# A change to a kernel

A Trainium2 kernel in raw Bass. Each change is traced through the code before it is run; then its result is given, and at the end why.

## The inputs

From the reference program:

~~~python
kernel_name = 'mk_conv_preact_d4_conv_nhwc1024_f3d105'
~~~

The reference program's inputs, by name, type and shape:

~~~text
x: float32 [4, 16, 16, 1024]
L0_conv_Wq: float32 [1024, 1024]
L0_conv_Wk: float32 [1024, 256]
L0_conv_Wv: float32 [1024, 256]
L0_conv_q_gamma: float32 [1024]
L0_conv_q_beta: float32 [1024]
L0_conv_q_mean: float32 [1024]
L0_conv_q_var: float32 [1024]
L0_conv_v_gamma: float32 [256]
L0_conv_v_beta: float32 [256]
L0_conv_v_mean: float32 [256]
L0_conv_v_var: float32 [256]
L0_conv_rel_pos_emb: float32 [31, 31, 256, 1]
L1_conv_Wq_lb: float32 [8, 64, 1024]
L1_conv_Wk_lb: float32 [8, 64, 1024]
L1_conv_Wv_lb: float32 [8, 64, 1024]
L1_conv_Wq_la: float32 [8, 64, 1024]
L1_conv_Wk_la: float32 [8, 64, 1024]
L1_conv_Wv_la: float32 [8, 64, 1024]
L1_conv_Wo: float32 [1024, 1024]
L2_conv_qkv_w: float32 [1024, 3072]
L2_conv_qkv_b: float32 [3072]
L2_conv_proj_w: float32 [1024, 1024]
L2_conv_proj_b: float32 [1024]
L2_conv_rel_pos_h: float32 [111, 64]
L2_conv_rel_pos_w: float32 [55, 64]
L3_conv_filters: float32 [3, 3, 1, 1]
L3_conv_core0: float32 [32, 4]
L3_conv_core1: float32 [64, 64]
L3_conv_core2: float32 [64, 64]
L3_conv_core3: float32 [4, 32]
L3_conv_bias: float32 [1024]
~~~

## The kernel

This version passes the check below. Parts that the changes do not touch are left out, as marked.

~~~python
from contextlib import ExitStack
import numpy as np
import concourse.bass as bass
from concourse import mybir
F32 = mybir.dt.float32
F32R = mybir.dt.float32r
BF16 = mybir.dt.bfloat16
ALU = mybir.AluOpType
ACT = mybir.ActivationFunctionType
AX = mybir.AxisListType.X
P = 128
B = 4
SIDE = 16
N = SIDE * SIDE
T = B * N
C = 1024
CK = C // P
HALF = 512
PAIRS = 8
# ... lines 20 to 29 left out
STAGES = ((1, 0), (1, 1), (2, 0), (2, 1))
ITEMS = len(STAGES) * PAIRS
SLOTS0 = 24
Q_BLOCKS = (0, 2, 4, 6, 1, 3, 5, 7)
# ... lines 34 to 40 left out
    def up(self, ins, k=1):
# ... lines 42 to 44 left out
def build(nc, A, out):
    outer = ExitStack()
    with outer:
        names = [0]
        def sem(name):
            names[0] += 1
            return outer.enter_context(nc.semaphore(f"{name}_{names[0]}"))
# ... lines 52 to 54 left out
        PS = outer.enter_context(nc.psum_tensor("PS", [P, 8, HALF], F32))
        xT = sb(outer, "xT", [P, CK, T])
        sb(outer, "apart0", [P, 264])
        XB = sb(outer, "XB", [P, 2, 2, CK, HALF], F32R)
        xb_at = nc.sbuf_base - 4 * 4 * CK * HALF
        sb(outer, "apart1", [P, 248])
        ident = sb(outer, "ident", [P, P])
        identb = sb(outer, "identb", [P, P], BF16)
        maskb = sb(outer, "maskb", [P, 2, P], BF16)
        bn = sb(outer, "bn", [P, 40])
        bias = sb(outer, "bias", [P, 40])
# ... lines 66 to 81 left out
        def carve(at, shape, dt=F32, base=arena_at):
# ... lines 83 to 88 left out
        ET = carve(20480, [P, 2, 961])
# ... lines 90 to 99 left out
        def half_blocks():
            at, n = {}, HB0
# ... lines 102 to 106 left out
            for layer in (1, 2):
                put(*((layer, kind, 0, half) for half in range(2) for kind in "VQ"))
                for j in range(PAIRS):
# ... lines 110 to 116 left out
                    if j in (PAIRS // 2 - 1, PAIRS - 1):
                        second = j // (PAIRS // 2)
                        for o in range(CK):
                            halves = ((0, 1) if not second else ("again0", "again1")) if layer == 1 else (second,)
# ... lines 121 to 123 left out
        block_at = half_blocks()
        sources = [None] * CK + [CK + 2 * n + half for n in Q_BLOCKS for half in range(2)]
        slots = {}
        def take(key, layer, kind, number, halves=range(2)):
# ... lines 128 to 148 stand in the diff
            earlier = [k for k in range(n) if slot_of[k] == slot]
            slot_of.append(slot)
            turn_of.append(len(earlier) + 1)
# ... lines 152 to 156 left out
        def w_load(sp, n):
# ... lines 158 to 163 left out
            half, cols = n // 4, slice((n % 4) * P, (n % 4) * P + P)
            of_v = A["w"][0:4].rearrange("(h b) p n -> h p b n", h=2)[half][:, :, cols]
            of_k = A["w"][4:8].rearrange("(b h) p n -> h p b n", h=2)[half][:, :, cols]
            for i, src in enumerate((of_v, of_k)):
                dst = raw[:, 2 * P * i:2 * P * i + 2 * P].rearrange("p (b n) -> p b n", b=2)
                sp.dma_start(dst, src).then_inc(w_landed[s], 16)
        def w_split(pool, n):
            raw, hi, lo = w_slot(n)
# ... lines 172 to 176 left out
            pool.tensor_tensor(lo, raw, hi.bitcast(F32), ALU.subtract).then_inc(w_ready, 1)
# ... lines 178 to 181 left out
        class Norm:
            def __init__(self, batches):
# ... lines 184 to 193 left out
                self.lo = [sem(f"xl_ready{h}") for h in range(2)]
# ... lines 195 to 199 left out
            def aggregate(self, chunks, stats):
                nc.vector.wait_ge(self.stats, stats)
                for c in chunks:
                    for k in range(c * B, c * B + B):
                        last = nc.vector.bn_aggr(mv[:, :, k], bst[:, k, :])
                last.then_inc(self.aggr, len(chunks))
            def group_stats(self, i):
                nc.vector.wait_ge(self.aggr, self.batches[i][1])
                group_moments(self.step, self.steps)
# ... lines 209 to 293 left out
            def aggregate(self, t, chunks, stats):
                nc.vector.wait_ge(self.stats, 2 * CK * t + stats)
                for c in chunks:
                    for k in (2 * c, 2 * c + 1):
                        last = nc.vector.bn_aggr(mv[:, :, k], bst[:, k, :])
                last.then_inc(self.aggr, len(chunks))
            def group_stats(self, t):
                nc.vector.wait_ge(self.aggr, CK * (t + 1))
                group_moments(self.step, self.steps)
# ... lines 303 to 336 left out
        norm = HalfNorm()
        first_layer = layer0(nc, A, outer, locals())
        later_layers(nc, A, out, outer, locals())
def layer0(nc, A, outer, g):
    PS, xT, ident, identb, maskb, mv = (g[x] for x in ("PS", "xT", "ident", "identb", "maskb", "mv"))
    bn, bias, neghalf = (g[x] for x in ("bn", "bias", "neghalf"))
# ... lines 343 to 345 left out
    norm, et_in = g["norm0"], g["et_in"]
    Qs, VT, ks, ET = g["Qs"], g["VT"], g["ks"], g["ET"]
    qT = carve(8192, [P, 2, T])
    KT = carve(10240, [P, 2, T])
# ... lines 350 to 504 left out
        for i, (dst, at) in enumerate(((VT[:, 0, :], 0), (VT[:, 1, :], 2), (KT[:, 0, :], 4), (KT[:, 1, :], 6))):
# ... lines 506 to 524 left out
        def evac_q(jp):
            for k in range(4):
                n = 4 * jp + k
                q, at = Q_BLOCKS[n], 2 * (k % 2)
                w_wait_used(act, 2 * n + 9)
                nc.scalar.activation(qT[:, k % 2, :], PS[:, at:at + 2, :].rearrange("p a n -> p (a n)"),
                                     ACT.Identity, bias=bns[:, 3, q:q + 1],
                                     scale=bns[:, 2, q:q + 1]).then_inc(q_evac, 1)
# ... lines 533 to 601 left out
def later_layers(nc, A, out, outer, g):
    PS, xT, XB, ident, identb, maskb, bias = (g[x] for x in ("PS", "xT", "XB", "ident", "identb", "maskb", "bias"))
    ttA, ttB, r2c, neghalf = (g[x] for x in ("ttA", "ttB", "r2c", "neghalf"))
    sem, sb, carve, norm, x_part = (g[x] for x in ("sem", "sb", "carve", "norm", "x_part"))
    w_load, w_split, w_slot, w_wait_used = (g[x] for x in ("w_load", "w_split", "w_slot", "w_wait_used"))
    w_used, w_ready, slot_of, slots = (g[x] for x in ("w_used", "w_ready", "slot_of", "slots"))
# ... lines 608 to 611 left out
    SCALE = 64 ** -0.5
# ... lines 613 to 628 left out
    kh, kl = (carve(8192 + HALF * i, [P, HALF], F32R) for i in range(2))
    qh, ql = ([carve(at + HALF * i, [P, HALF], F32R) for at in (9216, 10240)] for i in range(2))
    kf = carve(11264, [P, HALF])
    both_rel = carve(11776, [P, 2, 2, SIDE, SIDE])
    v = carve(12800, [P, 4, P])
    vT = carve(13312, [P, HALF])
    prob = carve(13824, [P, 4, 2, N])
# ... lines 636 to 638 left out
    own_rel = carve(19968, [P, 2, 4, 48])
    strips = nc.dram_tensor("strips", (2, HALF, P), F32).ap()
    probT = carve(16384, [P, 4, HALF])
    nmax = sb(outer, "nmax", [P, 4, 2])
    psum_ = sb(outer, "psum", [P, 4, 2])
    prec = sb(outer, "prec", [P, 4, 2])
    kb = sb(outer, "kb", [P, PAIRS])
# ... lines 646 to 648 left out
    K = w_raw[:, 0, :].rearrange("p (a n) -> p a n", a=2)
# ... lines 650 to 666 left out
    v_evac = sem("v_evac")
    v_tr = sem("v_tr")
    v_ready = sem("v_ready")
    q_hi = sem("q_hi")
    q_lo = sem("q_lo")
    k_hi = sem("k_hi")
    k_lo = sem("k_lo")
    s_done = sem("s_done")
    masked = sem("masked")
    p_max = sem("p_max")
    p_exp = sem("p_exp")
    p_rec = sem("p_rec")
    p_norm = sem("p_norm")
    t_done = sem("t_done")
    t_evac = sem("t_evac")
    o_done = sem("o_done")
    o_hi = sem("o_hi")
    o_lo = sem("o_lo")
    sum_done = sem("sum_done")
    rel_done = sem("rel_done")
    rel_evac = sem("rel_evac")
    strips_out = sem("strips_out")
    strips_in = [sem(f"strips_in{a}") for a in range(2)]
    rel_sum = sem("rel_sum")
    rel_added = sem("rel_added")
# ... lines 692 to 717 left out
        for first in range(2):
            for second in range(2):
                groups.append((kind, (b, first, second)))
    for kind, b in ("K", 0), ("K", 1), ("K", 2), ("Y", 0), ("K", 3), ("Y", 1), ("Y", 2), ("Y", 3):
# ... lines 722 to 740 left out
        for i, (kind, d) in enumerate(groups):
# ... lines 742 to 770 left out
        src = PS[:, i % 8, :].rearrange("p (x y h) -> p x y h", x=8, y=SIDE)
# ... lines 772 to 822 left out
        def stats_of(b, nh, vt):
            evacuated(dve, at_group["Y", (b, nh, vt)])
            for c in (4 * nh + vt, 4 * nh + 2 + vt):
                norm.chunk_stats(b // 2, c, (b % 2,))
# ... lines 827 to 869 left out
    def lambda_pool(pool):
# ... lines 871 to 874 left out
        def term_of_a(r, to):
            for a in range(4):
# ... lines 877 to 879 left out
                last = nc.gpsimd.tensor_tensor(o, i0, i1, ALU.mult)
            return last
        def term_of_b(half):
            def term_of(r, to):
                for o2 in range(4):
# ... lines 885 to 887 left out
                    last = nc.gpsimd.tensor_tensor(o, i0, i1, ALU.mult)
# ... lines 889 to 902 left out
        for half in range(2):
            factor(term_of_b(half), HALF, ttB[:, half * HALF:half * HALF + HALF], slice(32, 64))
        norm.power(0)
    def layer_of(i):
        return STAGES[i // PAIRS][0]
    def ahead_of(i):
        return layer_of(i) == 1 and i % PAIRS >= PAIRS // 2
    def spans(i):
        if layer_of(i) == 2:
            return ((0, N), (0, N))
        return ((0, N), (P, N)) if ahead_of(i) else ((0, P), (0, N))
    def tiles(i):
        at, r = 0, []
        for kt_ in range(2):
            for qt in range(2):
                lo, hi = spans(i)[qt]
                if lo <= kt_ * P < hi:
                    r.append((kt_, qt, at))
                    at += P
# ... lines 922 to 935 stand in the diff
        def chunk_of(key, c, rhs, bank):
            n = slots[key, c // 4]
            _, hi, lo = w_slot(n)
            if c % 4 == 0:
                pe.wait_ge(w_ready, n + 1)
            for k, (wt, hl) in enumerate(((hi, 0), (lo, 0), (hi, 1))):
                m = nc.tensor.matmul(PS[:, bank, :], wt[:, (c % 4) * P:(c % 4) * P + P], rhs(hl, c),
                                     start=c == k == 0, stop=c == CK - 1 and k == 2)
            if c % 4 == 3:
                m.then_inc(w_used[slot_of[n]], 1)
# ... lines 946 to 1005 stand in the diff
                pe.wait_ge(v_ready, i + 1)
                if i:
                    pe.wait_ge(o_hi, i)
                    pe.wait_ge(o_lo, i)
                if i % PAIRS == 0 and i:
                    pe.wait_ge(sum_done, CK * (i // PAIRS))
            n0 = 4 * i + 2 * a
            if layer_of(i) == 2:
                for kt_ in range(2):
                    for hh in range(2):
                        m = nc.tensor.matmul(PS[64 * hh:64 * hh + 64, O, a * N:a * N + N],
                                             v[:, 2 * a + kt_, 64 * hh:64 * hh + 64],
                                             probT[:, (n0 + hh) % 4, kt_ * N:kt_ * N + N], start=kt_ == 0, stop=kt_ == 1)
            else:
                whole, part = (1, 0) if ahead_of(i) else (0, 1)
                w_at, p_at, p_col = (P, 0, 0) if ahead_of(i) else (0, N, 64)
                for hh in range(2):
                    col = a * N + hh * P
                    for kt_, at, width, to in ((whole, w_at, N, col), (part, p_at, P, col + p_col)):
                        for r in range(2):
                            m = nc.tensor.matmul(PS[64 * r:64 * r + 64, O, to:to + width // 2],
                                                 v[:, 2 * a + kt_, 64 * hh:64 * hh + 64],
                                                 probT[:, (n0 + hh) % 4, at + r:at + width:2],
                                                 start=kt_ == whole, stop=kt_ == part)
            m.then_inc(o_done, 1)
        def relative(i):
            if i == ITEMS or layer_of(i) == 1:
# ... lines 1033 to 1039 stand in the diff
                    for hh in range(2):
                        rows = slice(64 * hh, 64 * hh + 64)
                        to = PS[:, REL[hh], 64 * tt:64 * tt + 64].rearrange("p (t n) -> p t n", t=2)
                        m = nc.tensor.matmul(to, x[rows, tt * P:tt * P + P], y[rows, :, 32 * hh:32 * hh + 32],
                                             start=k == 0, stop=k == 2)
                        if (tt, k) == (3, 2):
                            m.then_inc(rel_done, 1)
        def out_block(s, o, chunks):
            for c in chunks:
                beside = 3 if s == 3 else 2
# ... lines 1050 to 1064 stand in the diff
                pe.wait_ge(bd_ready, i // 4 + 1)
            if i >= 2:
                pe.wait_ge(m_lo, i - 1)
            for s in range(2):
# ... lines 1069 to 1120 stand in the diff
    def attention_act(act):
        def evac_v(i):
# ... lines 1123 to 1149 stand in the diff
            product_done(act, (i, "Q"))
# ... lines 1151 to 1161 stand in the diff
                return
            if i > LO_KEYS:
                act.wait_ge(strips_out, 16 * (i - LO_KEYS))
            for hh in range(2):
                act.wait_ge(rel_done, 2 * (i - LO_KEYS) + hh + 1)
                nc.scalar.activation(all_rel[:, :, :, hh, :],
                                     PS[:, REL[hh], 0:4 * 64].rearrange("p (t a n) -> p t a n", t=4, a=2), ACT.Copy).then_inc(rel_evac, 1)
        def evac_k(i):
            if i == ITEMS:
# ... lines 1171 to 1180 stand in the diff
            act.wait_ge(o_done, 2 * i + 2)
            if s and j == 0:
                product_done(act, (s - 1, "O", CK - 1))
# ... lines 1184 to 1208 stand in the diff
    def o_parts(i):
        j = i % PAIRS
        if layer_of(i) == 1:
# ... lines 1212 to 1283 stand in the diff
            nc.vector.tensor_tensor(lo, src, hi.bitcast(F32), ALU.subtract).then_inc(o_lo, 1)
        def add_out(s, o):
            h = STAGES[s][1]
            product_done(dve, (s, "O", o))
            x, src = xT[:, o, h * HALF:h * HALF + HALF], PS[:, out_bank(s, o), :]
            if STAGES[s][0] == 1:
                ins = nc.vector.tensor_tensor(x, src, x, ALU.add)
            else:
                ins = nc.vector.scalar_tensor_tensor(x, src, bias[:, 24 + o:25 + o], x, ALU.add, ALU.add)
            ins.then_inc(sum_done, 1)
        def stats_of(s, o):
# ... lines 1295 to 1320 stand in the diff
                for c in (2 * j - 2, 2 * j - 1):
# ... lines 1322 to 1343 stand in the diff
        for tt in range(4):
            at = buf * HALF * P + tt * P * P + 15
            for k, first, steps in ((0, at - 8 * (tt % 2), (SIDE * P - 1, P)), (1, at + 64, (SIDE * P, P - 1))):
                near = bass.AP(strips.tensor, first, [[steps[0], 8], [steps[1], SIDE], [1, 48]])
                sp.dma_start(own_rel[:, k, tt, :], near).then_inc(strips_in[tt // 2], 16)
# ... lines 1349 to 1374 stand in the diff
            if n == slots[(3, "O", 0), 1]:
                masked_factor(pool, 1)
            if n == slots[(3, "O", 3), 1]:
# ... lines 1378 to 1381 left out
    def masked_factor(pool, i):
        if i == 0:
            pool.wait_ge(norm.hi, 5 * CK)
            pool.wait_ge(norm.lo, 5 * CK)
        if i == 1:
            pool.wait_ge(rel_sum, 4 * (ITEMS - LO_KEYS))
# ... lines 1388 to 1393 left out
        nc.gpsimd.tensor_tensor(o, fac, msk, ALU.mult).then_inc(bd_ready, 1)
    def m_views(i):
        src = PS[:, PT + i % 2, :].rearrange("p (b k a) -> p b k a", b=2, k=CK)
        return src, *(t.rearrange("p k (a b) -> p b k a", b=32)[:, 2 * i:2 * i + 2, :, :] for t in (Mh, Ml))
    def head_of_m(act, i):
        act.wait_ge(m_done, i + 1)
        src, hi, _ = m_views(i)
        nc.scalar.activation(hi, src, ACT.Copy).then_inc(m_hi, 1)
    def rest_of_m(dve, i):
        dve.wait_ge(m_hi, i + 1)
        src, hi, lo = m_views(i)
        nc.vector.tensor_tensor(lo, src, hi.bitcast(F32), ALU.subtract).then_inc(m_lo, 1)
    def x3(hl, b, c, at):
        cols = slice((b % 2) * N + at, (b % 2) * N + at + P)
        return norm.out(4 + b // 2, hl, c)[:, cols]
    def u_view(hl, b, tt, oh_):
        cols = slice((b % 2) * N + tt * P, (b % 2) * N + tt * P + P)
        whole = XB[:, 0, hl, :, :] if b < 2 else norm.last[:, hl, :, :]
        return whole[:, 4 * oh_:4 * oh_ + 4, cols]
    def last_pe(pe):
        pe.wait_ge(m_lo, 16)
        def channel_product(b):
            for tt in range(2):
                for half in range(2):
# ... lines 1418 to 1425 stand in the diff
                        for k, (hl, w) in enumerate(((0, Mh), (0, Ml), (1, Mh))):
                            m = nc.tensor.matmul(PS[:, bank, :], x3(hl, b, c, tt * P), w[:, c, half * HALF:half * HALF + HALF],
                                                 start=c == k == 0, stop=c == CK - 1 and k == 2)
# ... lines 1429 to 1450 left out
    def last_act(act):
# ... lines 1452 to 1456 left out
        def relu(b):
            for op in range(4):
                i = 4 * b + op
                act.wait_ge(f_done, i + 1)
                if i == 0:
                    act.wait_ge(norm.lo, 6 * CK)
# ... lines 1463 to 1468 left out
                last.then_inc(relu_done, 1)
        for b in range(B):
            for tt in range(2):
                act.wait_ge(u_done, 4 * b + 2 * tt + 2)
                for half in range(2):
                    nc.scalar.activation(u_view(0, b, tt, half), PS[:, 2 * tt + half, :].rearrange("p (c n) -> p c n", c=4),
                                         ACT.Copy).then_inc(u_hi, 1)
# ... lines 1476 to 1612 left out
    mask = np.zeros((2, P, P), np.float32)
# ... lines 1614 to 1657 left out
~~~

## The check

Each version is built for the chip and then run in the instruction-level simulator with its race detector on. The run must end, and the outputs must be finite and agree with the reference within bounds. A version can fail by a data race, a semaphore race, a deadlock, NaN or inf, wrong values, a read of memory that it has not written, or a refusal by the build. The simulator fills memory that was never written with NaN and refuses most reads of bytes that still belong to an earlier tile.

## Change 1, to the kernel above

~~~diff
--- before.py
+++ after.py
@@ -128,21 +128,26 @@
             for half in halves:
                 slots[key, half] = len(sources)
                 sources.append(block_at[layer, kind, number, half])
-        def take_item(i, halves=range(2)):
-            for kind in "QKV":
-                take((i, kind), STAGES[i // PAIRS][0], kind, i % PAIRS, halves)
-        take_item(0, (0,))
-        take_item(0, (1,))
+        def take_block(i, kind, halves=range(2)):
+            take((i, kind), STAGES[i // PAIRS][0], kind, i % PAIRS, halves)
+        for half, first in ((0, ((0, "Q"), (0, "K"), (1, "Q"))), (1, ((0, "Q"), (1, "Q"), (0, "K")))):
+            for i, kind in first:
+                take_block(i, kind, (half,))
+        take_block(0, "V", (0,))
         for i in range(ITEMS):
+            s, j = i // PAIRS, i % PAIRS
             if i + 1 < ITEMS:
-                take_item(i + 1)
-            if i == ITEMS - 1:
-                for half in range(2):
-                    for o in range(3):
-                        take((3, "O", o), 2, "O", o, (half,))
-            if i % PAIRS == PAIRS - 1:
-                for o in range(3 if i == ITEMS - 1 else 0, CK):
-                    take((i // PAIRS, "O", o), STAGES[i // PAIRS][0], "O", o)
+                take_block(i + 1, "K")
+            if s and j == 0:
+                for o in range(CK):
+                    take((s - 1, "O", o), STAGES[s - 1][0], "O", o)
+            take_block(i, "V", range(0 if i else 1, 2))
+            if i + 2 < ITEMS:
+                take_block(i + 2, "Q")
+            for o in {ITEMS - 2: (0,), ITEMS - 1: (1, 2)}.get(i, ()):
+                take((3, "O", o), 2, "O", o, (0,))
+        for o in range(CK):
+            take((3, "O", o), 2, "O", o, (1,) if o < 3 else range(2))
         slot_of, turn_of, landed_at, before_it = [], [], [], []
         for n in range(len(sources)):
             slot = n % 2 if n < SLOTS0 else (n - SLOTS0) % 3
@@ -922,14 +927,17 @@
         return r
     S, PT, O, X = 2, 4, 6, 7
     REL = (X, 0)
-    PJ = {"Q": 0, "K": 1, "V": 0}
     LO_KEYS = 2 * PAIRS
+    LAST = ITEMS - 1
     def bank_of(i, kind):
-        return PT if (i, kind) == (0, "V") else PJ[kind]
+        first = {(1, "Q"): 2, (0, "V"): O, (2, "Q"): 0, (LAST, "V"): 1}
+        return first.get((i, kind), {"Q": 0 if i == 0 else 1, "K": 1, "V": 0}[kind])
+    def turned_bank(i):
+        return O if i == LAST else X
     def out_bank(s, o):
-        return (1, X, 0)[o % 3] if s == 3 else O + o % 2
-    M_AFTER = {(0, 0): (), (1, 0): (), (2, 0): (), (0, 1): (0, 1), (1, 1): (2, 3), (2, 1): (4, 5), (3, 0): (6,), (3, 1): (7,),
-               (4, 0): (8,), (4, 1): (9,), (5, 0): (10, 11), (5, 1): (12,), (6, 0): (13,), (6, 1): (14,), (7, 0): (15,), (7, 1): ()}
+        return (0, X, 1)[o % 3] if s == 3 else (0, O)[o % 2]
+    M_AFTER = {(0, 1): (), (1, 1): (0, 1), (2, 1): (2, 3), (3, 0): (4,), (3, 1): (5, 6),
+               (4, 0): (7,), (4, 1): (8, 9), (5, 0): (10, 11), (5, 1): (12,), (6, 0): (13,), (6, 1): (14,), (7, 0): (15,), (7, 1): ()}
     def product_done(eng, key):
         w_wait_used(eng, slots[key, 1])
     def attention_pe(pe):
@@ -946,60 +954,64 @@
         def project(i, kind, chunks):
             if i == ITEMS:
                 return
-            h = STAGES[i // PAIRS][1]
+            h, stage_starts = STAGES[i // PAIRS][1], i and i % PAIRS == 0
             for c in chunks:
-                if c == 0 and kind == "Q":
-                    pe.wait_ge(v_evac, i)
-                if c == 0 and kind == "K":
-                    pe.wait_ge(k_hi, i)
-                    pe.wait_ge(k_lo, i)
-                if i and c == 0 and kind == "V":
+                if c == 0 and kind == "K" and i:
                     pe.wait_ge(q_hi, i + 1)
                     pe.wait_ge(q_lo, i + 1)
-                    if layer_of(i) == 2:
-                        pe.wait_ge(rel_evac, 2 * (i - LO_KEYS) + 2)
-                if i == c == 0:
+                if c == 0 and (kind == "Q" and i > 2 or (i, kind) == (LAST, "V")):
+                    pe.wait_ge(k_hi, min(i, LAST) + (kind == "V"))
+                    pe.wait_ge(k_lo, min(i, LAST) + (kind == "V"))
+                if c == 0 and kind == "V" and i:
+                    pe.wait_ge(v_evac, i)
+                    if i == 1:
+                        pe.wait_ge(q_hi, 3)
+                        pe.wait_ge(q_lo, 3)
+                    if LO_KEYS <= i + 1 < ITEMS:
+                        pe.wait_ge(rel_evac, 2 * (i + 1 - LO_KEYS) + 2)
+                    if stage_starts:
+                        pe.wait_ge(sum_done, CK * (i // PAIRS) - 1)
+                if c == 0 and (i, kind) in ((0, "Q"), (0, "K"), (1, "Q"), (0, "V")):
                     evacuated(pe, len(groups) - 8 + bank_of(i, kind))
-                if i % PAIRS == 0 and kind == "Q":
+                if i % PAIRS == 0 and kind == "Q" or (i, kind) == (1, "Q"):
                     norm.ready(i // PAIRS, c)
                 chunk_of((i, kind), c, lambda hl, c: x_part(hl, h, c), bank_of(i, kind))
         def scores(i, a):
             if a == 0:
-                pe.wait_ge(q_hi, i + 1)
-                pe.wait_ge(q_lo, i + 1)
+                pe.wait_ge(q_hi, 2 if i == 0 else i + 1)
+                pe.wait_ge(q_lo, 2 if i == 0 else i + 1)
                 pe.wait_ge(k_hi, i + 1)
                 pe.wait_ge(k_lo, i + 1)
-            if 2 * i + a:
-                pe.wait_ge(p_exp, 2 * (2 * i + a))
+            if i:
+                pe.wait_ge(t_evac, 4 * (i - 1) + 2 * a + 2)
             for qt, (lo, hi) in enumerate(spans(i)):
                 at = qt * N
                 qs, cols = slice(a * N + qt * P, a * N + qt * P + P), slice(a * N + lo, a * N + hi)
                 for k, (x, y) in enumerate(((qh[i % 2], kh), (qh[i % 2], kl), (ql[i % 2], kh))):
                     for hh in range(2):
                         rows = slice(64 * hh, 64 * hh + 64)
-                        m = nc.tensor.matmul(PS[:, S + hh, at + lo:at + hi], x[rows, qs], y[rows, cols],
+                        m = nc.tensor.matmul(PS[:, S + 2 * a + hh, at + lo:at + hi], x[rows, qs], y[rows, cols],
                                              start=k == 0, stop=k == 2)
                         if (qt, k) == (1, 2):
                             m.then_inc(s_done, 1)
         def turn_values(i):
             pe.wait_ge(v_evac, i + 1)
-            if i % PAIRS == 0 and i:
-                pe.wait_ge(sum_done, CK * (i // PAIRS))
             if i:
                 pe.wait_ge(v_ready, i)
-            if layer_of(i) == 2:
-                pe.wait_ge(rel_evac, 2 * (i - LO_KEYS) + 2)
+            if LO_KEYS <= i + 1 < ITEMS:
+                pe.wait_ge(rel_evac, 2 * (i + 1 - LO_KEYS) + 2)
+            if i == LAST:
+                pe.wait_ge(o_hi, i)
+                pe.wait_ge(o_lo, i)
             for tt in range(4):
-                m = nc.tensor.transpose(PS[:, X, tt * P:tt * P + P], vT[:, tt * P:tt * P + P], ident[:, :])
+                m = nc.tensor.transpose(PS[:, turned_bank(i), tt * P:tt * P + P], vT[:, tt * P:tt * P + P], ident[:, :])
             m.then_inc(v_tr, 1)
-        def turn_probs(i, a):
-            for n in (4 * i + 2 * a, 4 * i + 2 * a + 1):
-                pe.wait_ge(p_norm, n + 1)
-                if n >= 2:
-                    pe.wait_ge(t_evac, n - 1)
-                for kt_, qt, at in tiles(i):
-                    m = nc.tensor.transpose(PS[:, PT + n % 2, at:at + P], prob[:, n % 4, qt, kt_ * P:kt_ * P + P], ident[:, :])
-                m.then_inc(t_done, 1)
+        def turn_probs(i, k):
+            n = 4 * i + k
+            pe.wait_ge(p_norm, n + 1)
+            for kt_, qt, at in tiles(i):
+                m = nc.tensor.transpose(PS[:, S + k, at:at + P], prob[:, k, qt, kt_ * P:kt_ * P + P], ident[:, :])
+            m.then_inc(t_done, 1)
         def attend(i, a):
             pe.wait_ge(t_evac, 4 * i + 2 * a + 2)
             if a == 0:
@@ -1033,7 +1045,8 @@
                 return
             pe.wait_ge(q_hi, i + 1)
             pe.wait_ge(q_lo, i + 1)
-            pe.wait_ge(v_ready, i)
+            pe.wait_ge(v_ready, i - 1)
+            pe.wait_ge(v_evac, i - 1)
             pe.wait_ge(tables_ready, 1)
             for tt in range(4):
                 for k, (x, y) in enumerate(((qh[i % 2], rel_hi), (qh[i % 2], rel_lo), (ql[i % 2], rel_hi))):
@@ -1050,15 +1063,19 @@
                 if c == 0 and o >= beside:
                     pe.wait_ge(sum_done, CK * s + o - beside + 1)
                 if c == 0 and o == 0 and s < 3:
-                    pe.wait_ge(o_hi, PAIRS * (s + 1))
-                    pe.wait_ge(o_lo, PAIRS * (s + 1))
+                    i = PAIRS * (s + 1)
+                    pe.wait_ge(o_hi, i)
+                    pe.wait_ge(o_lo, i)
+                    pe.wait_ge(v_evac, i)
+                    if i >= LO_KEYS:
+                        pe.wait_ge(rel_evac, 2 * (i + 1 - LO_KEYS) + 2)
                 if s == 3 and o == 0:
                     pe.wait_ge(o_hi, PAIRS * s + c + 1)
                     pe.wait_ge(o_lo, PAIRS * s + c + 1)
-                if c == 0 and o == 1 and s in (1, 2):
-                    pe.wait_ge(rel_evac, 2 * PAIRS * (s - 1) + 2)
-                if c == 0 and o == 1 and s == 3:
-                    pe.wait_ge(v_ready, ITEMS)
+                if s == 3 and c == 0 and o in (0, 2):
+                    pe.wait_ge(v_evac, LAST if o == 0 else LAST + 1)
+                if s == 3 and c == 0 and o == 1:
+                    pe.wait_ge(v_ready, LAST)
                 chunk_of((s, "O", o), c, lambda hl, c: (oh, ol)[hl][:, c, :], out_bank(s, o))
         def build_m(i):
             if i % 4 == 0:
@@ -1069,52 +1086,110 @@
                 m = nc.tensor.matmul(PS[:, PT + i % 2, s * 256:s * 256 + 256], BD[(i // 4) % 2][:, (2 * i + s) % 8, :],
                                      ttA[:, :], start=True, stop=True)
             m.then_inc(m_done, 1)
-        for c in range(4):
-            for kind in "QKV":
-                project(0, kind, range(c, c + 1))
-        for kind in "QKV":
-            project(0, kind, range(4, CK))
-        for i in range(ITEMS - 1):
-            stage_ends = i % PAIRS == PAIRS - 1
-            if i % PAIRS:
+        def attention_block(i):
+            if i:
+                attend(i - 1, 0)
                 attend(i - 1, 1)
             scores(i, 0)
-            project(i + 1, "Q", range(0, 4))
-            turn_values(i)
-            project(i + 1, "Q", range(4, CK))
-            turn_probs(i, 0)
-            project(i + 1, "K", range(0, 3))
-            attend(i, 0)
             scores(i, 1)
             relative(i + 1)
-            project(i + 1, "K", range(3, CK))
-            project(i + 1, "V", range(0, 2))
-            turn_probs(i, 1)
-            if stage_ends:
-                project(i + 1, "V", range(2, 4))
-                attend(i, 1)
-                project(i + 1, "V", range(4, CK))
-                for o in range(CK):
-                    out_block(i // PAIRS, o, range(CK))
+        for c in range(4):
+            project(0, "Q", range(c, c + 1))
+            project(0, "K", range(c, c + 1))
+            project(1, "Q", range(c, c + 1))
+        project(0, "Q", range(4, CK))
+        project(1, "Q", range(4, CK))
+        project(0, "K", range(4, CK))
+        project(0, "V", range(0, 4))
+        attention_block(0)
+        project(1, "K", range(0, 6))
+        turn_probs(0, 0)
+        project(1, "K", range(6, CK))
+        project(0, "V", range(4, 6))
+        turn_probs(0, 1)
+        project(0, "V", range(6, CK))
+        project(2, "Q", range(0, 2))
+        turn_probs(0, 2)
+        project(2, "Q", range(2, 4))
+        turn_values(0)
+        project(2, "Q", range(4, 6))
+        turn_probs(0, 3)
+        project(2, "Q", range(6, CK))
+        for i in range(1, LAST - 1):
+            attention_block(i)
+            project(i + 1, "K", range(0, 6))
+            turn_probs(i, 0)
+            project(i + 1, "K", range(6, CK))
+            if i % PAIRS == 0:
+                s = i // PAIRS - 1
+                out_block(s, 0, range(0, 2))
+                turn_probs(i, 1)
+                out_block(s, 0, range(2, 7))
+                turn_probs(i, 2)
+                out_block(s, 0, range(7, CK))
+                out_block(s, 1, range(0, 3))
+                turn_probs(i, 3)
+                out_block(s, 1, range(3, CK))
+                for o in range(2, CK):
+                    out_block(s, o, range(CK))
+                project(i, "V", range(CK))
+                project(i + 2, "Q", range(0, 2))
+                turn_values(i)
+                project(i + 2, "Q", range(2, CK))
             else:
-                project(i + 1, "V", range(2, 4 if i == ITEMS - 2 else CK))
-        i = ITEMS - 1
+                project(i, "V", range(0, 2))
+                turn_probs(i, 1)
+                project(i, "V", range(2, 7))
+                turn_probs(i, 2)
+                project(i, "V", range(7, CK))
+                project(i + 2, "Q", range(0, 2))
+                turn_values(i)
+                project(i + 2, "Q", range(2, 3))
+                turn_probs(i, 3)
+                project(i + 2, "Q", range(3, CK))
+        i = LAST - 1
+        attention_block(i)
+        project(LAST, "K", range(0, 6))
+        turn_probs(i, 0)
+        project(LAST, "K", range(6, CK))
+        project(i, "V", range(0, 2))
+        turn_probs(i, 1)
+        project(i, "V", range(2, 7))
+        turn_probs(i, 2)
+        project(i, "V", range(7, CK))
+        out_block(3, 0, range(0, 2))
+        turn_values(i)
+        out_block(3, 0, range(2, 4))
+        turn_probs(i, 3)
+        i = LAST
+        attend(i - 1, 0)
         attend(i - 1, 1)
         scores(i, 0)
-        project(i, "V", range(4, CK))
-        out_block(3, 0, range(0, 3))
         scores(i, 1)
-        out_block(3, 0, range(3, 4))
+        project(i, "V", range(0, 6))
+        turn_probs(i, 0)
+        project(i, "V", range(6, CK))
+        out_block(3, 1, range(0, 2))
+        turn_probs(i, 1)
+        out_block(3, 1, range(2, 4))
         turn_values(i)
-        turn_probs(i, 0)
-        out_block(3, 1, range(0, 4))
+        out_block(3, 2, range(0, 2))
+        turn_probs(i, 2)
+        out_block(3, 2, range(2, 4))
+        turn_probs(i, 3)
+        out_block(3, 0, range(4, 7))
         attend(i, 0)
-        out_block(3, 2, range(0, 2))
-        turn_probs(i, 1)
-        out_block(3, 2, range(2, 4))
         attend(i, 1)
-        for o in range(CK):
-            for half in range(0 if o >= 3 else 1, 2):
+        out_block(3, 1, range(4, 7))
+        out_block(3, 0, range(7, CK))
+        out_block(3, 1, range(7, CK))
+        for k in M_AFTER[1, 1]:
+            build_m(k)
+        out_block(3, 2, range(4, CK))
+        for k in M_AFTER[2, 1]:
+            build_m(k)
+        for o in range(3, CK):
+            for half in range(2):
                 out_block(3, o, range(4 * half, 4 * half + 4))
                 for k in M_AFTER[o, half]:
                     build_m(k)
@@ -1123,27 +1198,27 @@
             product_done(act, (i, "V"))
             if i:
                 act.wait_ge(v_tr, i)
+            src = PS[:, bank_of(i, "V"), :]
             if layer_of(i) == 1:
-                ins = nc.scalar.activation(vT, PS[:, bank_of(i, "V"), :], ACT.Copy)
+                ins = nc.scalar.activation(vT, src, ACT.Copy)
             else:
-                ins = nc.scalar.activation(vT, PS[:, PJ["V"], :], ACT.Identity, bias=bias[:, 16 + i % PAIRS:17 + i % PAIRS])
+                ins = nc.scalar.activation(vT, src, ACT.Identity, bias=bias[:, 16 + i % PAIRS:17 + i % PAIRS])
             ins.then_inc(v_evac, 1)
-        def exps(i, a):
-            for n in (4 * i + 2 * a, 4 * i + 2 * a + 1):
-                act.wait_ge(p_max, n + 1)
-                if n >= 4:
-                    act.wait_ge(t_done, n - 3)
-                for qt, (lo, hi) in enumerate(spans(i)):
-                    last = nc.scalar.activation(prob[:, n % 4, qt, lo:hi], PS[:, S + n % 2, qt * N + lo:qt * N + hi],
-                                                ACT.Exp, bias=nmax[:, n % 4, qt:qt + 1], accum_out=psum_[:, n % 4, qt:qt + 1])
-                last.then_inc(p_exp, 1)
-        def evac_t(i, a):
-            w = P * len(tiles(i))
-            for n in (4 * i + 2 * a, 4 * i + 2 * a + 1):
-                act.wait_ge(t_done, n + 1)
-                if n >= 4:
-                    act.wait_ge(o_done, n // 2 - 1)
-                nc.scalar.activation(probT[:, n % 4, 0:w], PS[:, PT + n % 2, 0:w], ACT.Copy).then_inc(t_evac, 1)
+        def exps(i, k):
+            n = 4 * i + k
+            act.wait_ge(p_max, n + 1)
+            if n >= 4:
+                act.wait_ge(t_done, n - 3)
+            for qt, (lo, hi) in enumerate(spans(i)):
+                last = nc.scalar.activation(prob[:, k, qt, lo:hi], PS[:, S + k, qt * N + lo:qt * N + hi],
+                                            ACT.Exp, bias=nmax[:, k, qt:qt + 1], accum_out=psum_[:, k, qt:qt + 1])
+            last.then_inc(p_exp, 1)
+        def evac_t(i, k):
+            n, w = 4 * i + k, P * len(tiles(i))
+            act.wait_ge(t_done, n + 1)
+            if i:
+                act.wait_ge(o_done, 2 * i)
+            nc.scalar.activation(probT[:, k, 0:w], PS[:, S + k, 0:w], ACT.Copy).then_inc(t_evac, 1)
         def evac_q(i):
             if i == ITEMS:
                 return
@@ -1151,11 +1226,11 @@
             if i >= 2:
                 act.wait_ge(s_done, 4 * i - 4)
             if layer_of(i) == 1:
-                nc.scalar.activation(qh[i % 2], PS[:, PJ["Q"], :], ACT.Copy).then_inc(q_hi, 1)
+                nc.scalar.activation(qh[i % 2], PS[:, bank_of(i, "Q"), :], ACT.Copy).then_inc(q_hi, 1)
             else:
                 if i > LO_KEYS:
                     act.wait_ge(rel_done, 2 * (i - LO_KEYS) - 2)
-                nc.scalar.activation(qh[i % 2], PS[:, PJ["Q"], :], ACT.Identity,
+                nc.scalar.activation(qh[i % 2], PS[:, bank_of(i, "Q"), :], ACT.Identity,
                                      bias=bias[:, i % PAIRS:i % PAIRS + 1]).then_inc(q_hi, 1)
         def evac_relative(i):
             if i == ITEMS or layer_of(i) == 1:
@@ -1171,10 +1246,10 @@
                 return
             product_done(act, (i, "K"))
             if layer_of(i) == 1:
-                ins = nc.scalar.activation(kh, PS[:, PJ["K"], :], ACT.Copy, scale=SCALE)
+                ins = nc.scalar.activation(kh, PS[:, bank_of(i, "K"), :], ACT.Copy, scale=SCALE)
             else:
                 act.wait_ge(kb_ready, 1)
-                ins = nc.scalar.activation(kh, PS[:, PJ["K"], :], ACT.Identity, bias=kb[:, i % PAIRS:i % PAIRS + 1], scale=SCALE)
+                ins = nc.scalar.activation(kh, PS[:, bank_of(i, "K"), :], ACT.Identity, bias=kb[:, i % PAIRS:i % PAIRS + 1], scale=SCALE)
             ins.then_inc(k_hi, 1)
         def evac_o(i):
             s, j = i // PAIRS, i % PAIRS
@@ -1184,25 +1259,35 @@
             hi, src = o_parts(i)[0], o_source(i)
             nc.scalar.activation(hi, src, ACT.Copy).then_inc(o_hi, 1)
         evac_q(0)
+        evac_q(1)
         evac_k(0)
         for i in range(ITEMS):
-            evac_v(i)
-            if i % PAIRS:
+            if i:
+                evac_q(i + 1)
                 evac_o(i - 1)
             exps(i, 0)
-            evac_q(i + 1)
-            evac_t(i, 0)
             evac_relative(i + 1)
             exps(i, 1)
-            evac_k(i + 1)
+            evac_t(i, 0)
+            exps(i, 2)
+            if i < LAST:
+                evac_k(i + 1)
+            else:
+                evac_v(i)
             evac_t(i, 1)
-            if i % PAIRS == PAIRS - 1:
-                evac_o(i)
+            exps(i, 3)
+            evac_t(i, 2)
+            if i < LAST and i % PAIRS:
+                evac_v(i)
+            evac_t(i, 3)
+            if i % PAIRS == 0:
+                evac_v(i)
             if 1 <= i % PAIRS <= 4:
                 for c in (2 * (i % PAIRS) - 2, 2 * (i % PAIRS) - 1):
                     norm.y(nc.scalar, i // PAIRS + 1, c)
                 for c in (2 * (i % PAIRS) - 2, 2 * (i % PAIRS) - 1):
                     norm.head(i // PAIRS + 1, c)
+        evac_o(LAST)
     def o_source(i):
         src = PS[:, O, :]
         return src.rearrange("p (b r c) -> p b r c", b=2, c=CK) if layer_of(i) == 1 else src
@@ -1212,72 +1297,68 @@
             return tuple(t.rearrange("p c (b j r) -> p b j r c", b=2, j=PAIRS)[:, :, j, :, :] for t in (oh, ol))
         return tuple(t[:, j, :] for t in (oh, ol))
     def attention_dve(dve):
-        def maxima(i, a):
-            for n in (4 * i + 2 * a, 4 * i + 2 * a + 1):
-                dve.wait_ge(s_done, n + 1)
-                if layer_of(i) == 1:
-                    on_diagonal = PS[:, S + n % 2, :].rearrange("p (a n) -> p a n", a=4)[:, 0::3, :]
-                    mask = maskb[:, int(ahead_of(i)):int(ahead_of(i)) + 1, :].broadcast_to([P, 2, P])
-                    nc.vector.tensor_tensor(on_diagonal, on_diagonal, mask, ALU.add).then_inc(masked, 1)
-                    dve.wait_ge(masked, n + 1)
-                    for qt, (lo, hi) in enumerate(spans(i)):
-                        last = nc.vector.tensor_reduce(nmax[:, n % 4, qt:qt + 1], PS[:, S + n % 2, qt * N + lo:qt * N + hi],
-                                                       AX, ALU.max, negate=True)
-                else:
-                    scores = PS[:, S + n % 2, :]
-                    dve.wait_ge(rel_sum, n - 4 * LO_KEYS + 1)
-                    nc.vector.tensor_tensor(scores, scores, both_rel[:, n % 2, :, :, :].rearrange("p a h w -> p (a h w)"), ALU.add)\
-                        .then_inc(rel_added, 1)
-                    dve.wait_ge(rel_added, n - 4 * LO_KEYS + 1)
-                    last = nc.vector.tensor_reduce(nmax[:, n % 4, :], PS[:, S + n % 2, :].rearrange("p (a n) -> p a n", a=2),
+        def maxima(i, k):
+            n, scores = 4 * i + k, PS[:, S + k, :]
+            dve.wait_ge(s_done, n + 1)
+            if layer_of(i) == 1:
+                on_diagonal = scores.rearrange("p (a n) -> p a n", a=4)[:, 0::3, :]
+                mask = maskb[:, int(ahead_of(i)):int(ahead_of(i)) + 1, :].broadcast_to([P, 2, P])
+                nc.vector.tensor_tensor(on_diagonal, on_diagonal, mask, ALU.add).then_inc(masked, 1)
+                dve.wait_ge(masked, n + 1)
+                for qt, (lo, hi) in enumerate(spans(i)):
+                    last = nc.vector.tensor_reduce(nmax[:, k, qt:qt + 1], scores[:, qt * N + lo:qt * N + hi],
                                                    AX, ALU.max, negate=True)
-                last.then_inc(p_max, 1)
-        def normalize(i, a):
-            for n in (4 * i + 2 * a, 4 * i + 2 * a + 1):
-                dve.wait_ge(p_exp, n + 1)
-                nc.vector.reciprocal(prec[:, n % 4, :], psum_[:, n % 4, :]).then_inc(p_rec, 1)
-                dve.wait_ge(p_rec, n + 1)
-                for qt, (lo, hi) in enumerate(spans(i)):
-                    last = nc.vector.tensor_scalar(prob[:, n % 4, qt, lo:hi], prob[:, n % 4, qt, lo:hi],
-                                                   prec[:, n % 4, qt:qt + 1], None, ALU.mult)
-                last.then_inc(p_norm, 1)
+            else:
+                dve.wait_ge(rel_sum, n - 4 * LO_KEYS + 1)
+                nc.vector.tensor_tensor(scores, scores, both_rel[:, n % 2, :, :, :].rearrange("p a h w -> p (a h w)"), ALU.add)\
+                    .then_inc(rel_added, 1)
+                dve.wait_ge(rel_added, n - 4 * LO_KEYS + 1)
+                last = nc.vector.tensor_reduce(nmax[:, k, :], scores.rearrange("p (a n) -> p a n", a=2), AX, ALU.max, negate=True)
+            last.then_inc(p_max, 1)
+        def normalize(i, k):
+            n = 4 * i + k
+            dve.wait_ge(p_exp, n + 1)
+            nc.vector.reciprocal(prec[:, k, :], psum_[:, k, :]).then_inc(p_rec, 1)
+            dve.wait_ge(p_rec, n + 1)
+            for qt, (lo, hi) in enumerate(spans(i)):
+                last = nc.vector.tensor_scalar(prob[:, k, qt, lo:hi], prob[:, k, qt, lo:hi], prec[:, k, qt:qt + 1], None, ALU.mult)
+            last.then_inc(p_norm, 1)
         def take_v(i):
             dve.wait_ge(v_tr, i + 1)
             if i:
                 dve.wait_ge(o_done, 2 * i)
-            nc.vector.tensor_copy(v.rearrange("p a n -> p (a n)"), PS[:, X, :]).then_inc(v_ready, 1)
+            nc.vector.tensor_copy(v.rearrange("p a n -> p (a n)"), PS[:, turned_bank(i), :]).then_inc(v_ready, 1)
         def rest_of_q(i):
             if i == ITEMS:
                 return
             dve.wait_ge(q_hi, i + 1)
             if layer_of(i) == 1:
-                ins = nc.vector.tensor_tensor(ql[i % 2], PS[:, PJ["Q"], :], qh[i % 2].bitcast(F32), ALU.subtract)
+                ins = nc.vector.tensor_tensor(ql[i % 2], PS[:, bank_of(i, "Q"), :], qh[i % 2].bitcast(F32), ALU.subtract)
             else:
-                ins = nc.vector.scalar_tensor_tensor(ql[i % 2], PS[:, PJ["Q"], :], bias[:, i % PAIRS:i % PAIRS + 1],
+                ins = nc.vector.scalar_tensor_tensor(ql[i % 2], PS[:, bank_of(i, "Q"), :], bias[:, i % PAIRS:i % PAIRS + 1],
                                                      qh[i % 2].bitcast(F32), ALU.add, ALU.subtract)
             ins.then_inc(q_lo, 1)
         def rest_of_k(i):
             dve.wait_ge(k_hi, i + 1)
             if layer_of(i) == 1:
-                ins = nc.vector.scalar_tensor_tensor(kl, PS[:, PJ["K"], :], SCALE, kh.bitcast(F32), ALU.mult, ALU.subtract)
+                ins = nc.vector.scalar_tensor_tensor(kl, PS[:, bank_of(i, "K"), :], SCALE, kh.bitcast(F32), ALU.mult, ALU.subtract)
             else:
-                nc.vector.tensor_scalar(kf, PS[:, PJ["K"], :], SCALE, kb[:, i % PAIRS:i % PAIRS + 1], ALU.mult, ALU.add)\
+                nc.vector.tensor_scalar(kf, PS[:, bank_of(i, "K"), :], SCALE, kb[:, i % PAIRS:i % PAIRS + 1], ALU.mult, ALU.add)\
                     .then_inc(k_full, 1)
                 dve.wait_ge(k_full, i - LO_KEYS + 1)
                 ins = nc.vector.tensor_tensor(kl, kf, kh.bitcast(F32), ALU.subtract)
             ins.then_inc(k_lo, 1)
-        def sum_relative(i, a):
-            if i == ITEMS or layer_of(i) == 1:
+        def sum_relative(i, k):
+            if layer_of(i) == 1:
                 return
+            n, a, hh = 4 * i + k, k // 2, k % 2
             dve.wait_ge(strips_in[a], 16 * 4 * (i - LO_KEYS + 1))
-            for hh in range(2):
-                n = 4 * i + 2 * a + hh
-                of_row, of_col = (own_rel[:, k, 2 * a:2 * a + 2, 32 * hh:32 * hh + SIDE] for k in range(2))
-                of_row = of_row.rearrange("p a (h w) -> p a h w", w=1).broadcast_to([P, 2, SIDE, SIDE])
-                of_col = of_col.rearrange("p a (h w) -> p a h w", h=1).broadcast_to([P, 2, SIDE, SIDE])
-                if n >= 4 * LO_KEYS + 2:
-                    dve.wait_ge(rel_added, n - 4 * LO_KEYS - 1)
-                nc.vector.tensor_tensor(both_rel[:, n % 2, :, :, :], of_row, of_col, ALU.add).then_inc(rel_sum, 1)
+            of_row, of_col = (own_rel[:, r, 2 * a:2 * a + 2, 32 * hh:32 * hh + SIDE] for r in range(2))
+            of_row = of_row.rearrange("p a (h w) -> p a h w", w=1).broadcast_to([P, 2, SIDE, SIDE])
+            of_col = of_col.rearrange("p a (h w) -> p a h w", h=1).broadcast_to([P, 2, SIDE, SIDE])
+            if n >= 4 * LO_KEYS + 2:
+                dve.wait_ge(rel_added, n - 4 * LO_KEYS - 1)
+            nc.vector.tensor_tensor(both_rel[:, n % 2, :, :, :], of_row, of_col, ALU.add).then_inc(rel_sum, 1)
         def rest_of_o(i):
             dve.wait_ge(o_hi, i + 1)
             (hi, lo), src = o_parts(i), o_source(i)
@@ -1295,26 +1376,41 @@
             dve.wait_ge(sum_done, CK * s + o + 1)
             norm.chunk_stats(s + 2, o)
         rest_of_q(0)
+        rest_of_q(1)
         rest_of_k(0)
         nc.vector.tensor_scalar(kb[:, :], bias[:, 8:16], SCALE, None, ALU.mult).then_inc(kb_ready, 1)
+        norm.group_stats(1)
         for i in range(ITEMS):
             s, j = i // PAIRS, i % PAIRS
+            if i:
+                rest_of_q(i + 1)
+            if i and j == 0:
+                rest_of_o(i - 1)
             sum_relative(i, 0)
+            sum_relative(i, 1)
             maxima(i, 0)
+            maxima(i, 1)
             if j:
                 rest_of_o(i - 1)
             normalize(i, 0)
+            sum_relative(i, 2)
+            maxima(i, 2)
+            normalize(i, 1)
+            sum_relative(i, 3)
+            maxima(i, 3)
+            if i < LAST:
+                rest_of_k(i + 1)
+            normalize(i, 2)
+            normalize(i, 3)
+            if i and j == 0:
+                for o in range(CK):
+                    add_out(s - 1, o)
+                    if o:
+                        stats_of(s - 1, o - 1)
+                stats_of(s - 1, CK - 1)
+                norm.aggregate(s + 1, range(CK), 16)
+                norm.group_stats(s + 1)
             take_v(i)
-            if j == 0:
-                norm.group_stats(s + 1)
-            rest_of_q(i + 1)
-            sum_relative(i, 1)
-            maxima(i, 1)
-            normalize(i, 1)
-            if i + 1 < ITEMS:
-                rest_of_k(i + 1)
-            if j == PAIRS - 1:
-                rest_of_o(i)
             if j == 0:
                 norm.coefficients(s + 1)
             if 1 <= j <= 4:
@@ -1322,22 +1418,24 @@
                     norm.y(nc.vector, s + 1, c)
                 for c in (2 * j - 2, 2 * j - 1):
                     norm.rest(s + 1, c)
-            if j == PAIRS - 1:
-                for o in range(CK):
-                    for k in M_AFTER[o, 0] if s == 3 else ():
-                        rest_of_m(dve, k)
-                    add_out(s, o)
-                    if o:
-                        stats_of(s, o - 1)
-                    for k in M_AFTER[o, 1] if s == 3 else ():
-                        rest_of_m(dve, k)
-                stats_of(s, CK - 1)
-                norm.aggregate(s + 2, range(CK), 16)
-    def turn_strips(sp, i):
+        rest_of_o(LAST)
+        for o in range(CK):
+            for k in M_AFTER.get((o, 0), ()):
+                rest_of_m(dve, k)
+            add_out(3, o)
+            if o:
+                stats_of(3, o - 1)
+            for k in M_AFTER[o, 1]:
+                rest_of_m(dve, k)
+        stats_of(3, CK - 1)
+        norm.aggregate(5, range(CK), 16)
+    def strips_to_dram(sp, i):
         buf, done = i % 2, i - LO_KEYS
         sp.wait_ge(rel_evac, 2 * done + 2)
         whole = strips[buf].rearrange("(t p) n -> p t n", p=P)
         sp.dma_start(whole, all_rel[:, :, :, :, :].rearrange("p t a b n -> p t (a b n)")).then_inc(strips_out, 16)
+    def strips_from_dram(sp, i):
+        buf, done = i % 2, i - LO_KEYS
         sp.wait_ge(strips_out, 16 * (done + 1))
         if done:
             sp.wait_ge(rel_sum, 4 * done)
@@ -1349,26 +1447,28 @@
     def attention_sp(sp):
         for n in range(SLOTS0 + 2, len(sources)):
             w_load(sp, n)
-            if n == slots[(1, "Q"), 0]:
+            if n == slots[(1, "K"), 0]:
                 product_done(sp, (0, "Q"))
                 sp.dma_start(rel, A["rel"].rearrange("a p n -> p a n")).then_inc(tables_in, 16)
                 sp.dma_start(taps, A["taps"].partition_broadcast(P)).then_inc(consts3, 16)
                 sp.dma_start(near_x.rearrange("p a b -> p (a b)"), A["near_x"]).then_inc(consts3, 16)
                 sp.dma_start(near_y.rearrange("p a b c -> p (a b c)"), A["near_y"]).then_inc(consts3, 16)
             for i in range(LO_KEYS, ITEMS):
-                if n == slots[(i, "Q"), 1] + 6:
-                    turn_strips(sp, i)
+                if n == slots[(i, "K"), 0] + 6:
+                    strips_to_dram(sp, i)
+                if n == slots[(i, "K"), 0] + 7:
+                    strips_from_dram(sp, i)
     def attention_pool(pool):
         for n in range(SLOTS0 + 2, len(sources)):
             w_split(pool, n)
-            if n == slots[(1, "Q"), 0] + 3:
+            if n == slots[(1, "K"), 0] + 4:
                 pool.wait_ge(tables_in, 16)
                 flat, hi, lo = (x.rearrange("p a n -> p (a n)") for x in (rel, rel_hi, rel_lo))
                 nc.gpsimd.tensor_copy(hi, flat).then_inc(tables_hi, 1)
                 pool.wait_ge(tables_hi, 1)
                 nc.gpsimd.tensor_tensor(lo, flat, hi.bitcast(F32), ALU.subtract).then_inc(tables_ready, 1)
             for s in range(4):
-                if n == slots[(PAIRS * s + 1, "K"), 0]:
+                if n == slots[(PAIRS * s + 2, "Q"), 0]:
                     norm.power(s + 1)
             if n == slots[(ITEMS - 1, "Q"), 0]:
                 masked_factor(pool, 0)
@@ -1418,8 +1518,8 @@
                     bank = 2 * tt + half
                     if b:
                         pe.wait_ge(u_lo, 4 * (b - 1) + bank + 1)
-                    elif bank < 3:
-                        pe.wait_ge(sum_done, 4 * CK - 2 + bank)
+                    elif bank in (0, 2):
+                        pe.wait_ge(sum_done, 4 * CK - 1 + bank // 2)
                     for c in range(CK):
                         if b == 2 and bank == 0:
                             norm.ready(5, c)
~~~

### Trace

1. The diff, hunk by hunk.
- `take_item` becomes `take_block`: the order of `sources` and `slots`, so weight slots and `w_ready` counts change.
- Bank map: `bank_of`, `turned_bank`, `out_bank` and `M_AFTER` over PSUM banks 0 to 7.
- `project`: waits on `q_hi`, `k_hi`, `v_evac`, `rel_evac`, `sum_done`.
- `scores` and `turn_probs`: one bank per head, `S + k`, banks 2 to 5. `turn_values` writes `turned_bank(i)`.
- `relative` and `out_block`: new waits on `v_ready`, `v_evac`, `rel_evac`.
- The TensorE program order is rewritten, with `turn_probs(i, k)` per head.
- ScalarE: `exps`, `evac_t` per head, and a new loop order.
- VectorE: `maxima`, `normalize`, `sum_relative` per head, and a new loop order with the output sums one item later.
- Sync and GpSimd: strips split in two calls, trigger indices moved.
- `last_pe`: the `sum_done` waits for banks 0 and 2.

2. Weight order. The sources after the first blocks begin Q0 h0, K0 h0, Q1 h0, Q0 h1, Q1 h1, K0 h1, V0 h0. The loop at i = 0 then adds K1 (both halves), V0 h1, Q2. TensorE uses Q0, K0, Q1 interleaved for chunks 0 to 3, then `project(0, "Q", range(4, CK))`, Q1, K0, `project(0, "V", range(0, 4))`, K1, V0 chunks 4 to 7, Q2. The orders match. At i = 8 the take order is K9, the eight O blocks of stage 0, V8, Q10, and TensorE issues the same. At the end, i = 30 gives K31, V30, O0 h0, and i = 31 gives V31, O1 h0, O2 h0, then the second halves. TensorE uses O0 h0, V31, O1 h0, O2 h0, then O0 chunks 4 to 6, O1 chunks 4 to 6, and then both sevens. `w_ready` is met in order there, and two blocks are held at once, which three slots allow. This question closes.

3. Banks of the first items. Q0 is in bank 0, K0 in 1, Q1 in 2, V0 in 6, each preceded by `evacuated(pe, len(groups) - 8 + bank_of(i, kind))`. Does `scores(0, 0)` overwrite Q1 in bank 2 before it is copied out? `pe.wait_ge(q_hi, 2 if i == 0 else i + 1)` and the same on `q_lo` require both reads of Q1. `evac_q(1)` and `rest_of_q(1)` come before the loops, so the count 2 is reachable. Scores also land in banks 3 to 5, which held earlier groups. Bank 6 is V0's, and the printed lines show `evacuated` only for banks 0, 1, 2 and 6. What it counts is in left-out lines; if it is an ordered count, the wait for bank 6 covers 3 to 5.

4. Bank 1 is shared by Q and K. K(i) waits `pe.wait_ge(q_hi, i + 1)` and `q_lo`, so Q(i) has been read. Q(i) for i > 2 waits `k_hi` and `k_lo` of `min(i, LAST)`, so K(i-1) has been read. With i = 3, Q3 follows K2 at count 3. Q2 goes to bank 0, where Q0 was read before `scores(0)`. V1, in bank 0, waits `q_hi` 3 and `q_lo` 3. These writes are ordered.

5. The ScalarE order at i = 0, by hand, from the printed loop. First `evac_q(0)`, `evac_q(1)`, `evac_k(0)`. Then `exps(0, 0)`, `evac_relative(1)` which returns at layer 1, `exps(0, 1)`, `evac_t(0, 0)`, `exps(0, 2)`, `evac_k(1)`, `evac_t(0, 1)`, `exps(0, 3)`, `evac_t(0, 2)`. The line `if i < LAST and i % PAIRS:` is false because 0 % 8 = 0. Then comes `evac_t(0, 3)`, and only after it `if i % PAIRS == 0:` runs `evac_v(0)`.

6. The TensorE order at i = 0. After `attention_block(0)`: K1 chunks 0 to 5, `turn_probs(0, 0)`, K1 chunks 6 and 7, V0 4 and 5, `turn_probs(0, 1)`, V0 6 and 7, Q2 0 and 1, `turn_probs(0, 2)`, Q2 2 and 3, `turn_values(0)`, Q2 4 and 5, `turn_probs(0, 3)`.

7. Does `turn_values(0)` find its count? It opens with `pe.wait_ge(v_evac, i + 1)`, so `v_evac` >= 1. The increment is `ins.then_inc(v_evac, 1)` in `evac_v(0)`, on the ScalarE queue. Ahead of it there is `evac_t(0, 3)`, whose n is 3, with `act.wait_ge(t_done, n + 1)`, so `t_done` >= 4.

8. What raises `t_done`? `turn_probs` ends with `m.then_inc(t_done, 1)`, one per call. Calls 0, 1 and 2 give 3. The fourth is `turn_probs(0, 3)`, which stands behind `turn_values(0)` on TensorE. ScalarE waits for `t_done` 4 at 3, and TensorE waits for `v_evac` 1 at 0. The Trainium skill (PSUM) states that ScalarE's queue is strict FIFO, so `evac_v(0)` cannot pass the waiting copy. The same page has matmuls start in program order, and its TensorE counterpart allows only weight loads to be pulled ahead; the fourth transpose cannot overtake the wait.

9. Could another engine supply either count? `v_evac` is raised only in `evac_v` among the printed lines, and its name belongs to `later_layers`. VectorE reaches `normalize(0, 3)` and then `take_v(0)`, which waits `v_tr` 1, itself raised at the end of `turn_values(0)`. VectorE cannot break the circle either. The cycle needs no particular timing.

10. Is the placement consistent elsewhere? At i = 8, TensorE issues `turn_probs(8, 3)` inside the output blocks, then V8 and `turn_values(8)`, which agrees with `evac_v` last. At i = 1, TensorE issues `turn_values(1)` before `turn_probs(1, 3)`, and ScalarE runs `evac_v(1)` between `evac_t(1, 2)` and `evac_t(1, 3)`, which also agrees. At i = 31 `evac_v` stands before `evac_t(31, 1)`, and TensorE finishes V31 before `turn_probs(31, 1)`. Item 0 alone uses the middle-item order on TensorE and the stage-start order on ScalarE.

11. The scores share a bank with the transposes of their probabilities. `turn_probs` waits `p_norm`, which follows `p_exp`, so the scores in `S + k` have been read. The next scores wait `t_evac` at `4 * (i - 1) + 2 * a + 2`. For i = 1, a = 0 that is 2, which covers both heads of banks 2 and 3. No race appears there.

12. Weighing. The circle at item 0 is certain on every schedule: TensorE at `v_evac` >= 1 in `turn_values(0)`, ScalarE at `t_done` >= 4 in `evac_t(0, 3)`. It is met in the first item of the attention layers, before the later bank reuse could matter, and no earlier race was found in the printed lines. The forecast is a deadlock.

Verdict before the run: it deadlocks (chance of passing: 3 in 100).

### Result

The version deadlocked.

~~~text
DeadlockException: Deadlock detected!
simulate(): machine quiescent with 56 timeline(s) still parked — deadlock:
  core 0 I-1397: parked on SemWait { wait: SyncWait { sync_type: semaphore, id: 106, ant_name: Some("w_used2_38"), wait_mode: sem_ge_imm, wait_value: Some(4), wait_reg: None }, receive_overhead_ns: 35 }
  core 0 I-284: parked on SemWait { wait: SyncWait { sync_type: semaphore, id: 108, ant_name: Some("w_ready_40"), wait_mode: sem_ge_imm, wait_value: Some(39), wait_reg: None }, receive_overhead_ns: 0 }
  core 0 I-2924: parked on SemWait { wait: SyncWait { sync_type: semaphore, id: 176, ant_name: Some("t_done_164"), wait_mode: sem_ge_imm, wait_value: Some(4), wait_reg: None }, receive_overhead_ns: 8 }
  core 0 I-5236: parked on SemWait { wait: SyncWait { sync_type: semaphore, id: 164, ant_name: Some("v_tr_152"), wait_mode: sem_ge_imm, wait_value: Some(1), wait_reg: None }, receive_overhead_ns: 7 }
[cut]
~~~

## Trying a fix

Step 8 found it: the line waiting for `t_done_164` at 4 is `evac_t(0, 3)`, and `v_tr_152` at 1 is `take_v(0)`, fed by `turn_values(0)`. Item 0 needs `evac_v(0)` ahead of `evac_t(0, 3)`; mending ScalarE keeps the new TensorE order.

~~~diff
--- before.py
+++ after.py
@@ -1278,8 +1278,8 @@
             exps(i, 3)
             evac_t(i, 2)
-            if i < LAST and i % PAIRS:
+            if i == 0 or i < LAST and i % PAIRS:
                 evac_v(i)
             evac_t(i, 3)
-            if i % PAIRS == 0:
+            if i and i % PAIRS == 0:
                 evac_v(i)
             if 1 <= i % PAIRS <= 4:
~~~

V0's last chunks and `turn_probs(0, 2)` both precede `turn_values(0)` on TensorE, so `evac_v(0)` can finish after `evac_t(0, 2)` and release the fourth transpose. Items 8, 16 and 24 keep their late copy, and `evac_v` still runs once per item. Counts and storage do not change. The remaining risk is a later race or count hidden by this early stop, chiefly around layer 2 and the left-out lines. Chance of passing: 82 in 100.

The patched version passed the check.

The pass confirms that the circle is gone and that no second fault showed in the check; the patched version was not run on a chip. The patch cures the fault: ScalarE's order now follows TensorE's, and no wait is added. Item 0 gives up having `evac_t(0, 3)` ahead of `evac_v(0)`. Moving `turn_values(0)` behind `turn_probs(0, 3)` on TensorE would break the same circle. The two edited tests were run only together.

## Why change 1 failed

When two in-order queues wait on each other, each increment must stand ahead of any wait that depends on the other queue's answer to it. The rule is in the code's waits and in the Trainium skill's PSUM page: the ScalarE queue is strict FIFO and matmuls start in program order. Before the change, `evac_v(i)` opened each item on ScalarE, ahead of all its `evac_t` copies, so `turn_values(i)` could safely precede `turn_probs`. A chip would hang too (not run).

The trace in hindsight. Steps 5 to 8 decided it and hold. Step 10's comparison holds for items 1, 8 and 31; the patched version changes ScalarE's order for item 0 only. Step 3 rested partly on left-out lines, since the body of `evacuated` is not printed. The pass of the patched version shows that the check met no fault in the bank and weight orders of steps 2, 3, 4 and 11, which the patch leaves as they were.

To carry over. When a change reorders work on two in-order queues with a special case for the start of a stage, write out both queues for item 0 separately, since a test such as `i % PAIRS == 0` includes it while the other engine's code may treat it as a middle item.
